# A change to a kernel

A Trainium2 kernel in raw Bass. Each change is traced through the code before it is run; then its result is given, and at the end why.

## The inputs

The reference program's inputs, by name, type and shape:

~~~text
L0_attn_x: float32 [2, 512, 512]
L0_attn_w_qkv: float32 [512, 768]
L0_attn_w_o: float32 [512, 512]
L0_ffn_gate_w: float32 [1792, 512]
L0_ffn_gate_su: float32 [1792, 4]
L0_ffn_gate_sv: float32 [4, 512]
L0_ffn_up_w: float32 [1792, 512]
L0_ffn_up_su: float32 [1792, 4]
L0_ffn_up_sv: float32 [4, 512]
L0_ffn_down_w: float32 [512, 1792]
L0_ffn_down_su: float32 [512, 4]
L0_ffn_down_sv: float32 [4, 1792]
L1_attn_bv_q: float32 [4, 128]
L1_attn_bv_k: float32 [4, 128]
L1_attn_bv_v: float32 [4, 128]
L1_ffn_w1: float32 [1376, 512]
L1_ffn_w3: float32 [1376, 512]
L1_ffn_w2: float32 [512, 1376]
L1_ffn_lora_A1: float32 [16, 512]
L1_ffn_lora_B1: float32 [1376, 16]
L1_ffn_lora_A3: float32 [16, 512]
L1_ffn_lora_B3: float32 [1376, 16]
L1_ffn_lora_A2: float32 [16, 1376]
L1_ffn_lora_B2: float32 [512, 16]
~~~

## The kernel

This version passes the check below. Parts that the changes do not touch are left out, as marked.

~~~python
import concourse.bass as bass
from concourse import mybir
from contextlib import ExitStack
import numpy as np
F32 = mybir.dt.float32
F32R = mybir.dt.float32r
ALU = mybir.AluOpType
ACT = mybir.ActivationFunctionType
AXX = mybir.AxisListType.X
P = 128
B, S, D = 2, 512, 512
T = B * S
NT = T // P
NJ = S // P
NC = D // P
# ... lines 16 to 37 left out
class Norm:
    def __init__(self, nc, ctx, tag, src, dst, need, bank, ident, xT_hi, xT_lo, side="left"):
        sb = lambda n, s, d=F32: ctx.enter_context(nc.sbuf_tensor(f"{tag}_{n}", s, d, side=side))
        sem = lambda n: nc.alloc_semaphore(f"{tag}_{n}")
        self.src, self.dst, self.need, self.bank = src, dst, need, bank
# ... lines 43 to 46 left out
        self.ident, self.xT_hi, self.xT_lo = ident, xT_hi, xT_lo
# ... lines 48 to 69 left out
    def pe_transpose(self, pe, t, bank_used_by):
# ... lines 71 to 73 left out
        for c in range(NC):
            last = pe.transpose(self.bank(t)[:, c * P:(c + 1) * P], self.dst[:, t, c * P:(c + 1) * P], self.ident[:, :])
# ... lines 76 to 89 left out
def stack_lo(dve, stack, raw, left, right, hi_done, value, done):
    dve.wait_ge(hi_done, value)
    for rows, cols in ((slice(64, 96), left), (slice(32, 64), right)):
        if cols.stop > cols.start:
            dve.tensor_tensor(stack[rows, cols], raw[rows, cols], f32(stack[rows, cols]), ALU.subtract).then_inc(done, 1)
# ... lines 95 to 119 left out
        at = D + 2 * o * P
# ... lines 121 to 212 left out
class Down:
# ... lines 214 to 217 left out
        self.n, self.combine, self.bank, self.w_dram, self.lr, self.hid = n, combine, bank, w_dram, lr, hid
# ... lines 219 to 263 left out
    def dve_wlo(self, dve, o):
        if o in self.lo_home:
            dve.wait_ge(*self.lo_home[o])
        dve.wait_ge(self.whi, o + 1)
        dve.tensor_tensor(self.low[o], self.w_eff[:, :], f32(self.high[o]), ALU.subtract).then_inc(self.wlo, 1)
# ... lines 269 to 283 left out
    def pe_chunk(self, pe, b, o):
# ... lines 285 to 289 left out
        for i in range(NJ):
# ... lines 291 to 295 left out
            own = slice(i * P, (i + 1) * P)
# ... lines 297 to 324 left out
def qkv_stage(nc, e, d, att):
    with ExitStack() as ctx:
# ... lines 327 to 334 left out
        lr_raw = e.lr0_raw = sb("lr0_raw", [96, e.lr0.shape[1]])
# ... lines 336 to 342 left out
        norm = Norm(nc, ctx, "norm0", x_sb, x_sb, lambda t: (x_loaded[t], 16), lambda t: e.bank[4 + t % NJ], e.ident,
# ... lines 344 to 346 left out
        lr_in, lr_hi = sem("lr0_loaded"), e.lr0_hi
        lr_lo, products, stored = e.lr0_lo, e.rope_products, e.rope_stored
# ... lines 349 to 357 left out
        def half_of(n, part):
            if pairs[n][1] == 0:
                return e.bank[2 * (n % 2)][KV * FR * part:KV * FR * (part + 1), :]
            return e.bank[bank_of(n, part)][:, :]
        def bank_of(n, part):
            return 2 * (n % 2) + (1 - part if n == 2 else part)
        def sync(sp):
            sp.dma_start(e.ident[:, :], d["ident"]).then_inc(e.ident_in, 16)
# ... lines 366 to 372 left out
            sp.dma_start(lr_raw[:, :], d["lr0"]).then_inc(lr_in, 16)
# ... lines 374 to 376 left out
            def store_pair(n, parts=(0, 1)):
# ... lines 378 to 381 left out
                for part, src in ((0, rot_hi), (1, rot_lo)):
                    if part not in parts:
                        continue
                    for r in range(2):
                        sp.dma_start(dst[part][b, r, :, h0:h0 + nh, :].rearrange("f h s -> h f s"),
# ... lines 387 to 398 left out
            att.last_pair_low = (lo_ready, len(pairs))
# ... lines 400 to 434 left out
        def scalar(act):
# ... lines 436 to 467 left out
            for n in range(len(pairs)):
                if n == 1:
                    stack_hi(act, e.lr0, lr_raw, slice(0, LR0_FIRST), lr_in, 16, lr_hi)
# ... lines 471 to 483 left out
        def vector(dve):
# ... lines 485 to 503 left out
            for n, (b, k) in enumerate(pairs):
# ... lines 505 to 516 left out
                if n == 2:
                    stack_lo(dve, e.lr0, lr_raw, slice(0, D), slice(D, LR0_FIRST), lr_hi, 1, lr_lo)
# ... lines 519 to 523 left out
        def tensor(pe):
            pe.wait_ge(e.ident_in, 16)
            def pair(n):
# ... lines 527 to 532 left out
                for c, r in chunk_first if n == 1 else half_first:
                    own = slice(0, P) if k == 0 else slice(*cols[k][r])
# ... lines 535 to 544 left out
            def value_rows(b):
                own = slice(5 * P, 6 * P)
# ... lines 547 to 550 left out
            def turn_values(b):
                pe.wait_ge(v_rows, b + 1)
                for j in range(NJ):
                    last = pe.transpose(e.bank[6 + b][:, j * P:(j + 1) * P], v_row[:, b, j * P:(j + 1) * P], e.ident[:, :])
                last.then_inc(norm.transposed, 1)
            def identity_products(count):
                for _ in range(count):
                    pe.matmul(e.bank[0][:, 0:P], e.ident[:, :], e.ident[:, :], start=True, stop=True)
# ... lines 559 to 570 left out
            value_rows(0)
            pair(3)
            turn_values(0)
            pe.wait_ge(lr_lo, 2)
            for factor in range(2):
                up.pe_factor(pe, 0, factor)
            pair(4)
            value_rows(1)
            pair(5)
            turn_values(1)
        return Stage(sync, gpsimd, scalar, vector, tensor)
class Ring:
    def __init__(self, banks, first):
        self.banks, self.order, self.done, self.first = banks, {}, [], first
    def place(self, unit, sem, value):
        self.order[unit] = len(self.done)
        self.done.append((sem, value))
    def bank(self, unit):
        return self.banks[self.order[unit] % len(self.banks)]
    def free(self, pe, unit):
        n = self.order[unit] - len(self.banks)
        pe.wait_ge(*(self.done[n] if n >= 0 else self.first[n]))
class UpInRing(Up):
    def place_factor(self, ring, o, k):
        self.ring = ring
        ring.place(("factor", o, k), self.eff[k], o + 1)
    def factor_bank(self, o, k):
        return self.ring.bank(("factor", o, k)) if o else self.first_factors[k]
    def product_bank(self, o, b, k):
        return self.banks[k]
    def pe_factor(self, pe, o, k):
        if o:
            self.ring.free(pe, ("factor", o, k))
        self.gate_and_up(pe, self.factor_bank(o, k), o, k)
    def pe_product(self, pe, o, b, k, c):
        if c == 0:
            if b == 0:
                pe.wait_ge(self.wlo, 2 * o + 2)
            if 2 * o + b == 0:
                pe.wait_ge(*self.first_products)
            if 2 * o + b >= 1:
                pe.wait_ge(self.u if k == 0 else self.h, 2 * o + b)
        last = three_pass(pe, self.product_bank(o, b, k)[:, :], self.w_hi[:, o % 2, c, k, :], self.w_lo[:, o % 2, c, k, :],
                          self.xT_hi[b][:, c, :], self.xT_lo[b][:, c, :],
                          c == 0, c == NC - 1)
        if c == NC - 1:
            last.then_inc(self.mm, 1)
LEAD, EVERY = 4, 3
MAX_PIECES = [(3, h, 1) for h in range(4)] + [(2, h, 1) for h in range(4)] + [(1, 0, 2), (1, 2, 2), (0, 0, 4)]
MAX_END = [1, 2, 3, 4, 5, 6, 7, 8, 10, 12, 16]
MAX_BURST = [(0, 2), (2, 5), (5, 8), (8, 11)]
KEY_PIECES = [(j, i) for i in (3, 2, 1, 0) for j in range(i + 1)]
KEY_BURST = [(0, 2), (2, 5), (5, 8), (8, 10)]
KEYS = len(KEY_PIECES)
BLOCK_OF = {(j, i): sum(NJ - m for m in range(j)) + i - j for j, i in KEY_PIECES}
HIGH_AT, LOW_AT = 3, 0
BURSTS = 4 * (GROUPS + 1)
def burst_after(step):
    t, left = divmod(step - LEAD, EVERY)
    return t if left == EVERY - 1 and 0 <= t <= BURSTS else None
def factor_before(step):
    o, r = divmod(step, 16)
    first = (EVERY - 1 + LEAD - 16 * o) % EVERY
    return (o + 1, (r - first) // EVERY) if o + 1 < CH0 and r in (first, first + EVERY) else None
LATE_PAIR_HI_AT, LATE_PAIR_LO_AT = {6: 4, 8: 5}, {8: 4, 12: 5}
# ... lines 636 to 642 stand in the diff
DOWN_COMBINE, DOWN_HI, DOWN_LO = {212: 0, 215: 1, 218: 2}, {213: 0, 216: 1, 219: 2}, {213: 0, 216: 1, 219: 2}
HIDDEN_HI, HIDDEN_LO = {214: 0, 217: 1}, {215: 0, 218: 1}
def attention_stage(nc, e, d):
    with ExitStack() as ctx:
        sb = lambda n, s, dt=F32: ctx.enter_context(nc.sbuf_tensor(n, s, dt))
        sem = lambda n: nc.alloc_semaphore(n)
        up = UpInRing(nc, ctx, "up0", CH0, (ALU.mult, 1.0, ALU.mult), e.bank[0:2], d["w_gate_up0"], e.xT_hi, e.xT_lo, e.lr0,
                      e.hid, e.up0_raw)
        qst = sb("q_stack", [64 + STK, 2, REP, S], F32R)
        kst = sb("k_stack", [64 + STK, 2, S], F32R)
        pt = sb("probs", [P, KEYS, REP, P])
        att = sb("att_T", [P, 2, S])
        rmax = sb("row_max", [P, 2, 2, REP])
        negm = sb("minus_max", [P, 2, 2, REP])
        negrow = sb("minus_max_rows", [2 * REP, 2, P], F32R)
        lrd_raw = e.hid[0:96, 10:13, :].rearrange("p o t -> p (o t)")[:, 0:CH0 * P + D]
        lrd_hi, lrd_lo = sem("lrd0_hi"), sem("lrd0_lo")
        ones = sem("k_ones")
        stk = [sem(f"stack_loaded{n}") for n in range(4)]
        s1_mm, reduced = sem("max_scores_mm"), sem("maxima")
        neg_done, neg_mm, neg_copied = sem("minus_max_ready"), sem("minus_max_mm"), sem("minus_max_copied")
        neg_row = [sem(f"minus_max_row{i}") for i in range(NJ)]
        s2_mm, exp_done, masked, pv_mm, att_out = (sem("scores_mm"), sem("exp_done"), sem("masked"), sem("pv_mm"),
                                                   sem("att_out"))
        att_stored = [sem("att_stored0"), sem("att_stored1")]
        LOADS = 16 * 6
        def rows_of(g):
            return 64 * (g % 2), (g // 2) % 2
        def stages_of(t):
            n, k = divmod(t, 4)
            return dict(maxima=n if n < GROUPS else None, keys=n - 1 if 1 <= n <= GROUPS else None, at=k,
                        values=n - 2 if k == 0 and n >= 2 else None,
                        high=n if k == HIGH_AT and n < GROUPS else None,
                        low=n - 1 if k == LOW_AT and 1 <= n <= GROUPS else None)
        wide = Ring([e.bank[4], e.bank[3], e.bank[2]], [(up.eff[0], 1), (e.rope_products, 16), (e.rope_products, 24)])
        narrow = Ring(e.bank[5:8], [(up.eff[1], 1), (e.v_out, 1), (e.v_out, 2)])
        up.first_factors, up.first_products = e.bank[4:6], (e.rope_products, 20)
        for step in range(STEPS):
            if factor_before(step):
                up.place_factor(wide, *factor_before(step))
            if burst_after(step) is not None:
                s = stages_of(burst_after(step))
                if s["values"] is not None:
                    narrow.place(("values", s["values"]), att_out, s["values"] + 1)
                if s["maxima"] is not None:
                    for p in range(*MAX_BURST[s["at"]]):
                        wide.place(("maxima", s["maxima"], p), reduced, NJ * REP * s["maxima"] + MAX_END[p])
                if s["keys"] is not None:
                    for p in range(*KEY_BURST[s["at"]]):
                        narrow.place(("keys", s["keys"], p), exp_done, KEYS * s["keys"] + p + 1)
                if s["high"] is not None:
                    narrow.place(("minus_max", s["high"], 1), neg_copied, 2 * s["high"] + 1)
                if s["low"] is not None:
                    wide.place(("minus_max", s["low"], 0), neg_copied, 2 * s["low"] + 2)
        row_ring = [wide, narrow]
        def load_stack(sp, g):
            b, kv = g // KV, g % KV
            r, slot = rows_of(g)
            if g == 0:
                sp.wait_ge(ones, 4)
            if g == KV:
                for pair in e.rope_stored:
                    sp.wait_ge(pair, 192)
            if g >= 4:
                sp.wait_ge(s2_mm, KEYS * (g - 3))
            qh, ql, kh, kl = (x[b].rearrange("r f h s -> (r f) h s") for x in (e.q_hi, e.q_lo, e.k_hi, e.k_lo))
            qs = lambda x: x[:, REP * kv:REP * (kv + 1), :]
            for part, (q, k) in enumerate(((qh, kh), (qh, kl), (ql, kh))):
                at = slice(r + part * HD, r + (part + 1) * HD)
                sp.dma_start(f32(qst[at, slot, :, :]), qs(q)).then_inc(stk[g % 4], 16)
                sp.dma_start(f32(kst[at, slot, :]), k[:, kv, :]).then_inc(stk[g % 4], 16)
        def key_ones(pool):
            for g in range(4):
                r, slot = rows_of(g)
                pool.memset(f32(kst[r:r + STK, slot, :]), 1.0).then_inc(ones, 1)
            pool.wait_ge(ones, 4)
        def row_near(step):
            for near in range(step - 2, step + EVERY + 1):
                s = stages_of(burst_after(near)) if burst_after(near) is not None else {}
                if s.get("high") is not None:
                    return neg_row[2], 16 * (s["high"] + 1)
                if s.get("low") is not None:
                    return neg_row[0], 16 * (s["low"] + 1)
        def sync(sp):
            def store(g):
                sp.wait_ge(att_out, g + 1)
                sp.dma_start(e.att_dram[g // KV, g % KV], att[:, g % 2, :]).then_inc(att_stored[g % 2], 16)
            for step in range(STEPS):
                if factor_before(step - 1) and factor_before(step - 1)[1] == 1:
                    o = factor_before(step - 1)[0] + 1
                    if 2 < o < CH0:
                        if row_near(step):
                            sp.wait_ge(*row_near(step))
                        up.sp_load(sp, o)
                    if o == 6:
                        sp.wait_ge(e.lr0_lo, 2 + len(LR0_REST))
                        sp.dma_start(lrd_raw, d["lrd0"]).then_inc(e.lrd0_in, 16)
                    if o >= CH0 - 1:
                        first = 2 * (o - CH0 + 1)
                        sp.wait_ge(up.eff[1], o)
                        for chunk in range(first, first + 2):
                            e.down0.sp_load(sp, chunk)
                if burst_after(step) is not None and burst_after(step) % 4 == 0:
                    n = burst_after(step) // 4
                    if 2 <= n <= GROUPS:
                        store(n - 2)
                    if 3 <= n + 2 < GROUPS:
                        sp.wait_ge(neg_row[2], 16 * n)
                        load_stack(sp, n + 2)
                if burst_after(step - 2) is not None and burst_after(step - 2) in LATE_STORE:
                    n = LATE_STORE[burst_after(step - 2)]
                    sp.wait_ge(neg_row[0], 16 * (n + 1))
                    stage.store_late_pair(*LATE_PAIR[n])
            store(GROUPS - 1)
        def gpsimd(pool):
            def mask_keys(g, p):
                j, i = KEY_PIECES[p]
                if i == j:
                    pool.wait_ge(exp_done, KEYS * g + p + 1)
                    diag = pt[:, BLOCK_OF[j, i], :, :]
                    pool.affine_select(out=diag, in_=diag, compare_op=ALU.is_ge, fill=0.0, base=0,
                                       pattern=[[0, REP], [1, P]], channel_multiplier=-1).then_inc(masked, 1)
            for step in range(STEPS):
                if step in HIDDEN_LO:
                    e.down0.pool_hlo(pool, 0, HIDDEN_LO[step])
                if factor_before(step):
# ... lines 769 to 774 stand in the diff
                        for p in range(*KEY_BURST[s["at"]]):
                            mask_keys(s["keys"], p)
        def scalar(act):
            def minus_max_row(g, half):
                r, slot = rows_of(g)
                act.wait_ge(neg_mm, 2 * g + 2 - half)
                if g >= 1:
                    act.wait_ge(neg_row[2 * half], 16 * g)
                    act.wait_ge(neg_row[2 * half + 1], 16 * g)
                act.activation(negrow[:, half, :], row_ring[half].bank(("minus_max", g, half))[0:2 * REP, 0:P],
                               ACT.Copy).then_inc(neg_copied, 1)
                act.wait_ge(neg_copied, 2 * g + 2 - half)
                if g >= 4:
                    act.wait_ge(s2_mm, KEYS * (g - 3))
                row_out(g, 2 * half + 1)
            def row_out(g, i):
                r, slot = rows_of(g)
                act.dma_start(f32(qst[r + STK - 1:r + STK, slot, :, i * P:(i + 1) * P]),
                              f32(negrow[REP * (i % 2):REP * (i % 2 + 1), i // 2, :])).then_inc(neg_row[i], 16)
            def exp_piece(g, p):
                act.wait_ge(s2_mm, KEYS * g + p + 1)
                if p == 0 and g == 0:
                    act.wait_ge(*stage.last_pair_low)
                if p == 0 and g >= 1:
                    act.wait_ge(pv_mm, g)
                act.activation(pt[:, BLOCK_OF[KEY_PIECES[p]], :, :],
                               narrow.bank(("keys", g, p))[:, :].rearrange("p (h s) -> p h s", h=REP),
                               ACT.Exp).then_inc(exp_done, 1)
            def evacuate(g):
                act.wait_ge(pv_mm, g + 1)
                if g >= 2:
                    act.wait_ge(att_stored[g % 2], 16 * (g // 2))
                act.activation(att[:, g % 2, :], narrow.bank(("values", g))[:, :], ACT.Copy).then_inc(att_out, 1)
            for step in range(STEPS):
                if step in DOWN_HI:
                    e.down0.act_whi(act, DOWN_HI[step])
                if step in HIDDEN_HI:
                    e.down0.act_hhi(act, 0, HIDDEN_HI[step])
                if step in LR0_HI_AT:
                    own = LR0_REST[LR0_HI_AT[step]]
                    act.activation(e.lr0[:, own], e.lr0_raw[:, own], ACT.Copy).then_inc(e.lr0_hi, 1)
                if step in LRD0_HI_AT:
                    stack_hi(act, e.lrd0, lrd_raw, LRD0_PARTS[LRD0_HI_AT[step]], e.lrd0_in, 16, lrd_hi)
                if factor_before(step):
                    up.act_hi(act, *factor_before(step))
                if step % 16 in (4, 12):
                    up.act_tanh(act, step // 16, step % 16 // 8)
                if step in LATE_PAIR_HI_AT:
                    stage.act_late_pair(LATE_PAIR_HI_AT[step])
                if burst_after(step) is not None:
                    s = stages_of(burst_after(step))
                    if s["values"] is not None:
                        evacuate(s["values"])
                    if s["keys"] is not None:
                        for p in range(*KEY_BURST[s["at"]]):
                            exp_piece(s["keys"], p)
                    for half, g in ((0, s["low"]), (1, s["high"])):
                        if g is not None:
                            minus_max_row(g, half)
                            row_out(g, 2 * half)
        def vector(dve):
            def maxima(g, p):
                i, h, nh = MAX_PIECES[p]
                dve.wait_ge(s1_mm, 11 * g + p + 1)
                if p == 0 and g >= 1:
                    dve.wait_ge(neg_done, 2 * g)
                w = (i + 1) * P
                for n in range(nh):
                    own = wide.bank(("maxima", g, p))[:, n * w:(n + 1) * w]
                    dve.tensor_tensor_reduce(out=own, in0=own,
                                             in1=e.mask[:, S - w:S], scale=1.0, scalar=NEG, op0=ALU.add, op1=ALU.max,
                                             accum_out=rmax[:, i // 2, i % 2, h + n:h + n + 1]).then_inc(reduced, 1)
            def negate(g, half):
                dve.wait_ge(reduced, NJ * REP * g + (8 if half else 16))
                if g >= 1:
                    dve.wait_ge(neg_mm, 2 * g - half)
                dve.tensor_scalar(negm[:, half], rmax[:, half], -1.0, None, ALU.mult).then_inc(neg_done, 1)
            dve.wait_ge(e.mask_in, 16)
            for step in range(STEPS):
                o, r = divmod(step, 16)
                if step in DOWN_COMBINE:
                    e.down0.dve_combine(dve, DOWN_COMBINE[step])
# ... lines 857 to 862 stand in the diff
                    left, right = (slice(0, 0), LRD0_PARTS[part]) if part == 0 else (LRD0_PARTS[part], slice(0, 0))
                    stack_lo(dve, e.lrd0, lrd_raw, left, right, lrd_hi, part + 1, lrd_lo)
                if factor_before(step):
                    up.dve_combine(dve, *factor_before(step))
                if r == 0 and o >= 1:
                    up.dve_hidden(dve, o - 1, 1)
                if r in (5, 13):
                    up.dve_gate(dve, o, r // 8)
                if r == 8:
                    up.dve_hidden(dve, o, 0)
                if burst_after(step) is not None:
                    s = stages_of(burst_after(step))
                    if s["maxima"] is not None:
                        for p in range(*MAX_BURST[s["at"]]):
                            maxima(s["maxima"], p)
                        if s["at"] >= 2:
                            negate(s["maxima"], 3 - s["at"])
            up.dve_hidden(dve, CH0 - 1, 1)
        def tensor(pe):
            def max_scores(g, p):
                r, slot = rows_of(g)
                if p == 0:
                    pe.wait_ge(stk[g % 4], LOADS * (g // 4 + 1))
                K = slice(r, r + STK - 1)
                i, h, nh = MAX_PIECES[p]
                wide.free(pe, ("maxima", g, p))
                w = (i + 1) * P
                bank = wide.bank(("maxima", g, p))
                for n in range(nh):
                    last = pe.matmul(bank[:, n * w:(n + 1) * w], qst[K, slot, h + n, i * P:(i + 1) * P], kst[K, slot, 0:w],
                                     start=(n == 0), stop=(n == nh - 1), skip_group_check=True)
                last.then_inc(s1_mm, 1)
            def minus_max(g, half):
                pe.wait_ge(neg_done, 2 * g + 2 - half)
                row_ring[half].free(pe, ("minus_max", g, half))
                pe.transpose(row_ring[half].bank(("minus_max", g, half))[0:2 * REP, 0:P],
                             negm[:, half].rearrange("p i h -> p (i h)"), e.ident[:, :]).then_inc(neg_mm, 1)
            def key_scores(g, p):
                r, slot = rows_of(g)
                j, i = KEY_PIECES[p]
                if j == 0:
                    pe.wait_ge(neg_row[i], 16 * (g + 1))
                narrow.free(pe, ("keys", g, p))
                K = slice(r, r + STK)
                pe.matmul(narrow.bank(("keys", g, p))[:, :], kst[K, slot, j * P:(j + 1) * P], qst[K, slot, :, i * P:(i + 1) * P],
                          start=True, stop=True).then_inc(s2_mm, 1)
            def values(g):
                pe.wait_ge(masked, NJ * (g + 1))
                narrow.free(pe, ("values", g))
                b, kv = g // KV, g % KV
                pe.wait_ge(e.v_out, b + 1)
                bank = narrow.bank(("values", g))
                for j in range(NJ):
                    own = slice(BLOCK_OF[j, j], BLOCK_OF[j, j] + NJ - j)
                    for h in range(REP):
                        last = pe.matmul(bank[32 * h:32 * (h + 1), j * P:], e.v[:, b, j, kv, :], pt[:, own, h, :],
                                         start=(j == 0), stop=(j == NJ - 1), skip_group_check=True)
                last.then_inc(pv_mm, 1)
            for step in range(STEPS):
                if factor_before(step) and factor_before(step)[0] in (2, 5, 8, 11) and factor_before(step)[1] == 0:
                    pe.wait_ge(e.lr0_lo, 3 + (factor_before(step)[0] - 2) // 3)
                if step == min(DOWN_FACTOR):
                    pe.wait_ge(lrd_lo, len(LRD0_PARTS))
                if step in DOWN_FACTOR:
                    e.down0.pe_factor(pe, DOWN_FACTOR[step])
# ... lines 928 to 943 left out
        stage = Stage(sync, gpsimd, scalar, vector, tensor)
        stage.up, stage.load_stack, stage.key_ones, stage.att_stored = up, load_stack, key_ones, att_stored
        stage.before_down = dict(
# ... lines 947 to 951 left out
        return stage
def down0_stage(nc, e, d, attention, small):
    with ExitStack() as ctx:
        sb = lambda n, s, dt=F32: ctx.enter_context(nc.sbuf_tensor(n, s, dt))
        sem = lambda n: nc.alloc_semaphore(n)
        down = e.down0 = Down0(nc, ctx, "down0", CH0, (ALU.mult, 1.0, ALU.mult), e.bank, d["w_down0"], e.lrd0, e.hid, False,
                               e.down0_raw, small, (2, 3, 0, 1, 4, 5, 6, 7))
        before = attention.before_down
        down.factor_free, down.hidden = before["factor_free"], before["hidden"]
        down.hi_home, down.lo_home = before["hi_home"], before["lo_home"]
        down.bank_free = {1: (down.eff, 2), **before["bank_free"]}
# ... lines 963 to 975 left out
        rden_s, bc_mm, att_n = sem("rden_ready"), sem("broadcast_mm"), sem("att_normalised")
        a_hi_s, a_lo_s, o_mm = sem("att_hi_ready"), sem("att_lo_ready"), sem("att_out_mm")
        UNITS = [(b, c) for b in range(B) for c in range(NC)]
        bv = sb("bv", [3 * 32, P])
        sign, bind = sb("bind_sign", [3 * 32, P]), sb("bind", [3 * 32, P])
        alpha = sb("alpha", [3 * 32, 1])
        cols = sb("bind_cols", [P, 2 * 32])
        bv_in, bstep, b_t, vrow_st, vrow_in = (sem("bv_in"), sem("bind_steps"), sem("bind_transposed"), sem("v_row_stored"),
                                               sem("v_row_in"))
        e.vrow_in = vrow_in
        BIND_STEPS = 8
        norm = e.norm1
        def sync(sp):
            def load_att(n):
                b, c = UNITS[n]
# ... lines 991 to 997 left out
            for o in range(4, CH0):
                down.sp_load(sp, o)
                if o == 5:
# ... lines 1001 to 1003 left out
                    for b in range(B):
                        for copy in (slice(2 * b * HEADS, (2 * b + 1) * HEADS), slice((2 * b + 1) * HEADS, (2 * b + 2) * HEADS)):
# ... lines 1006 to 1008 left out
                if 6 <= o < 6 + len(UNITS):
# ... lines 1010 to 1015 left out
            sp.wait_ge(bc_mm, len(UNITS))
# ... lines 1017 to 1021 left out
            sp.wait_ge(bstep, BIND_STEPS)
            sp.dma_start(e.vrow_dram, bind[64:64 + H1, :]).then_inc(vrow_st, 16)
# ... lines 1024 to 1026 left out
        def gpsimd(pool):
            def att_low(n):
                b, c = UNITS[n]
# ... lines 1030 to 1054 left out
        def scalar(act):
            def att_half(n):
                b, c = UNITS[n]
                act.wait_ge(att_n, n + 1)
                if n >= 2:
                    pb, pc = UNITS[n - 2]
# ... lines 1061 to 1074 left out
                    down.act_whi(act, ahead)
                if o == 3:
                    act.wait_ge(sel_in, 16)
                    act.activation(sel[:, :, :], sel_raw[:, :, :], ACT.Copy).then_inc(sel_s, 1)
                if o == 5:
                    act.wait_ge(recip, 2)
                    act.activation(rden[:, :], den[:, :], ACT.Copy).then_inc(rden_hi, 1)
                if CH0 - 4 <= o < CH0 - 2:
                    wo_half(2 * (o - CH0 + 4))
                    wo_half(2 * (o - CH0 + 4) + 1)
                if o == CH0 - 3:
                    att_half(0)
                    att_half(1)
            down.act_hhi(act, 1, 0)
            down.act_hhi(act, 1, 1)
            for c in range(2, NC):
                att_half(c)
            layer1 = e.layer1
            for o in range(2, CH0):
                down.act_hhi(act, 1, o)
                if o == 4:
                    for t in range(NJ):
                        norm.act_std(act, t)
                if o == 5:
                    layer1.act_first_factors(act)
                if o == 6:
                    act.wait_ge(vrow_in, 16)
                    for t in range(NJ):
                        norm.act_hi(act, t)
                if o in (6, 7):
                    att_half(NC + o - 6)
                if o == 8:
                    for k in range(2):
                        layer1.up.act_hi(act, 0, k)
                if o in (10, 11):
                    layer1.up.act_hi(act, 1, o - 10)
                if o == 11:
                    att_half(NC + 2)
                if o == 12:
                    layer1.act_key(act, 0)
            layer1.act_value(act, 0)
            att_half(NC + 3)
            for t in range(NJ, NT - 1):
                norm.act_std(act, t)
            act.wait_ge(down.full, NT)
            norm.act_hi(act, NJ)
            norm.act_hi(act, NJ + 1)
            norm.act_std(act, NT - 1)
            norm.act_hi(act, NJ + 2)
        def vector(dve):
            def normalise(n):
                b, c = UNITS[n]
                dve.wait_ge(bc_mm, n + 1)
                dve.wait_ge(att_in[b], 16 * 2 * NC)
                dve.tensor_tensor(att[:, b, c, :], att[:, b, c, :], e.bank[6 + n % 2][:, :],
                                  ALU.mult).then_inc(att_n, 1)
            for o in range(down.AHEAD, CH0):
                down.dve_combine(dve, o)
                if o in (6, 7):
                    half = slice(S // 2 * (o - 6), S // 2 * (o - 5))
                    if o == 6:
                        dve.wait_ge(den_in, 64)
                    dve.reciprocal(den[:, half], den[:, half]).then_inc(recip, 1)
                if o == 8:
                    dve.wait_ge(rden_hi, 1)
# ... lines 1140 to 1148 stand in the diff
                dve.tensor_tensor(wo_lo[:, c, :], down.w_raw[:, (CH0 + c) % 4, :], f32(wo_hi[:, c, :]),
                                  ALU.subtract).then_inc(wo_lo_s, 1)
                normalise(NC + c)
            steps = [0]
            def step(ins):
                ins.then_inc(bstep, 1)
                steps[0] += 1
                dve.wait_ge(bstep, steps[0])
            dve.wait_ge(bv_in, 16)
            step(dve.tensor_scalar(sign[:, :], bv[:, :], 0.0, 2.0, ALU.is_ge, ALU.mult))
            step(dve.tensor_scalar(sign[:, :], sign[:, :], -1.0, None, ALU.add))
            step(dve.tensor_tensor(bind[:, :], bv[:, :], sign[:, :], ALU.mult))
            step(dve.reduce_sum(alpha[:, :], bind[:, :], axis=AXX))
            step(dve.tensor_scalar(bind[:, :], sign[:, :], alpha[:, 0:1], None, ALU.mult))
            step(dve.tensor_scalar(bind[:, :], bind[:, :], 1.0 / P, None, ALU.mult))
            step(dve.tensor_tensor(bind[:, :], bind[:, :], bv[:, :], ALU.subtract))
            step(dve.tensor_tensor(bind[:, :], bind[:, :], bv[:, :], ALU.add))
            dve.wait_ge(b_t, 1)
            step(dve.tensor_copy(cols[:, :], e.bank[6][:, 0:2 * 32]))
            step(dve.tensor_tensor(e.qk[:, :], cols[:, 0:H1], cols[:, 32:32 + H1], ALU.mult))
            def total(t):
                dve.wait_ge(down.full, t + 1)
                dve.tensor_tensor(res[:, t, :], res[:, t, :], down.acc(t)[:, :], ALU.add).then_inc(e.sum0, 1)
            dve.wait_ge(res_in, 16)
            for t in range(NJ):
                total(t)
                norm.dve_stats(dve, t)
            dve.wait_ge(a_lo_s, NC)
            for t in range(NJ):
                norm.dve_norm(dve, t)
            layer1 = e.layer1
            layer1.dve_first_factors(dve)
            for t in range(NJ):
                norm.dve_lo(dve, t)
            dve.wait_ge(down.hlo, CH0 + 4)
            for o in range(2):
                for k in range(2):
                    layer1.up.dve_combine(dve, o, k)
            dve.wait_ge(down.hlo, CH0 + 10)
            layer1.dve_key(dve, 0)
            layer1.dve_key_lo(dve, 0)
            layer1.dve_value_lo(dve, 0)
            for t in range(NJ, NT):
                total(t)
                norm.dve_stats(dve, t)
                if t == NJ:
                    dve.wait_ge(a_lo_s, len(UNITS))
                if t < NT - 1:
                    norm.dve_norm(dve, t)
            norm.dve_lo(dve, NJ)
            norm.dve_norm(dve, NT - 1)
            norm.dve_lo(dve, NJ + 1)
            norm.dve_lo(dve, NJ + 2)
        def tensor(pe):
            def broadcast(n):
                b, c = UNITS[n]
                if n == 0:
                    pe.wait_ge(sel_s, 1)
                    pe.wait_ge(rden_s, B)
                if n >= 2:
                    pe.wait_ge(att_n, n - 1)
                pe.matmul(e.bank[6 + n % 2][:, :], sel[:, n, :], rden[:, :], start=True, stop=True).then_inc(bc_mm, 1)
            def wo_tile(b, c, i):
                n, own = NC * b + c, slice(i * P, (i + 1) * P)
                return three_pass(pe, down.acc(NJ * b + i)[:, :], a_hi[:, n % 2, own], a_lo[:, n % 2, own],
                                  wo_hi[:, c, :], wo_lo[:, c, :], False, c == NC - 1)
            for o in range(CH0):
                down.pe_chunk(pe, 0, o)
                if 7 <= o < 7 + NC + 2:
                    broadcast(o - 7)
            for c in range(NC):
                if c >= 1 and NC + c + 1 < len(UNITS):
                    broadcast(NC + c + 1)
                pe.wait_ge(a_lo_s, c + 1)
                pe.wait_ge(wo_lo_s, c + 1)
                for i in range(NJ):
# ... lines 1225 to 1235 stand in the diff
                for i in range(NJ):
                    last = wo_tile(1, c, i)
                last.then_inc(o_mm, 1)
            for o in range(CH0 - 2):
                down.pe_chunk(pe, 1, o)
                if o == 4:
                    pe.wait_ge(e.sum0, NJ)
                    for t in range(NJ):
# ... lines 1244 to 1252 stand in the diff
                    k = CH0 + o
                    if i == 0:
                        pe.wait_ge(down.hlo, k + 1)
                    three_pass(pe, down.acc(NJ + i)[:, :], down.h_hi[:, k % 2, own], down.h_lo[:, k % 2, own],
                               down.high[o], down.low[o], False, False)
                for c in range(NC - 2, NC):
                    if i == 0:
                        pe.wait_ge(a_lo_s, NC + c + 1)
                    last = wo_tile(1, c, i)
                last.then_inc(down.full, 1)
                if i >= 2:
                    norm.pe_transpose(pe, NJ + i - 2, -1)
        return Stage(sync, gpsimd, scalar, vector, tensor)
U_STEPS = 22
SCORES_AT = [0, 4, 8, 12]
TANH_AT, MASK_AT, HI_AT, LO_AT = 1, 2, 3, 4
VALUES1_AT = [6, 10, 14, 18]
ROWS_AT, TURN_AT = 19, 21
LR1_FIRST = D + 4 * P
LRD1_PARTS = [slice(CH1 * P, CH1 * P + D)] + [slice(352 * n, 352 * (n + 1)) for n in range(4)]
LRD1_HI_AT, LRD1_LO_AT = {42: 0, 70: 1, 86: 2, 108: 3, 130: 4}, {44: 0, 72: 1, 88: 2, 110: 3, 132: 4}
LR1_REST = [slice(LR1_FIRST + 576 * n, LR1_FIRST + 576 * (n + 1)) for n in range(4)]
LR1_HI_AT, LR1_LO_AT = {6: 0, 8: 1, 10: 2, 12: 3}, {7: 0, 9: 1, 11: 2, 13: 3}
DOWN1_FACTOR, DOWN1_COMBINE = {161: 0, 164: 1, 173: 2}, {162: 0, 165: 1, 174: 2}
DOWN1_HI, DOWN1_LO = {163: 0, 166: 1, 175: 2}, {163: 0, 166: 1, 175: 2}
HIDDEN1_HI, HIDDEN1_LO = {168: 0, 170: 1}, {169: 0, 171: 1}
def layer1_stage(nc, e, d):
    with ExitStack() as ctx:
        sb = lambda n, s, dt=F32: ctx.enter_context(nc.sbuf_tensor(n, s, dt))
        sem = lambda n: nc.alloc_semaphore(n)
        norm, units = e.norm1, [(b, h) for b in range(B) for h in range(H1)]
        NL = D + 2 * CH1 * P
        FIRST = LR1_FIRST
        TRANSPOSE_AT, HI_OF, LO_OF = {1: NT - 2, 3: NT - 1}, {3: NT - 1}, {4: NT - 1}
        lr1 = sb("lr1", [96, NL], F32R)
        e.lrd1 = sb("lrd1", [96, CH1 * P + D], F32R)
        sb("down0_h_lo_kept", [P, 640])
        up = Up(nc, ctx, "up1", CH1, (ALU.mult, 2.0, ALU.add), e.bank[0:3] + e.bank[7:8], d["w_gate_up1"], norm.xT_hi, norm.xT_lo, lr1, None,
                e.up1_raw)
        up.first_factors = e.bank[0:4]
        lr_in, lr_hi, lr_lo = sem("lr1_loaded"), sem("lr1_hi"), sem("lr1_lo")
        lrd_in = sem("lrd1_loaded")
        xk = sb("xk_scaled", [P, S])
        xk_hi = sb("xk_hi", [P, 2, S], F32R)
        xk_lo = sb("xk_lo", [P, 2, S], F32R)
        vt = sb("v_scaled", [P, NJ, P])
        v_hi = sb("v1_hi", [P, 2, NJ, P], F32R)
        v_lo = sb("v1_lo", [P, 2, NJ, P], F32R)
        th = sb("weights1_T", [P, 2, S])
        a_hi = sb("weights1_hi", [P, 2, S], F32R)
        a_lo = sb("weights1_lo", [P, 2, S], F32R)
        e.hid1 = up.hid = sb("hidden1", [P, CH1, T])
        raw = e.hid1[0:96, :, :].rearrange("p o t -> p (o t)")
        lrd_raw = raw[:, CH1 * T - CH1 * P - D:]
        rest_raw = raw[:, CH1 * T - CH1 * P - D - (NL - FIRST):CH1 * T - CH1 * P - D]
        x_sum, k_s, k_hi_s, k_lo_s = sem("xk_sum"), sem("xk_ready"), sem("xk_hi_ready"), sem("xk_lo_ready")
        v_s, v_hi_s, v_lo_s = sem("v1_ready"), sem("v1_hi_ready"), sem("v1_lo_ready")
        sc_mm, th_s, mask_s = sem("scores1_mm"), sem("tanh1_ready"), sem("masked1")
        a_hi_s, a_lo_s, pv_mm, acc_s = sem("weights1_hi_ready"), sem("weights1_lo_ready"), sem("values1_mm"), sem("attention1_added")
        rows_s, turned = sem("attention1_rows_copied"), sem("attention1_turned")
        att_rows = e.den[:, 0:S]
        def width(j):
            return S - j * P
        def dve_key(dve, n):
            b, h = units[n]
# ... lines 1318 to 1397 left out
        def pe_turn(pe, n):
            pe.wait_ge(rows_s, n + 1)
            pe.wait_ge(*((acc_s, n) if n >= 1 else (norm.lo, NT)))
            for i in range(NJ):
                last = pe.transpose(e.bank[6][:, i * P:(i + 1) * P], att_rows[:, i * P:(i + 1) * P], e.ident[:, :])
# ... lines 1403 to 1475 left out
        def vector(dve):
            for o in range(CH1):
                for r in range(16):
# ... lines 1479 to 1486 left out
                    if step in LRD1_LO_AT:
                        part = LRD1_LO_AT[step]
                        left, right = (slice(0, 0), LRD1_PARTS[part]) if part == 0 else (LRD1_PARTS[part], slice(0, 0))
                        stack_lo(dve, e.lrd1, lrd_raw, left, right, lr_hi, part + 3 + len(LR1_REST), lr_lo)
# ... lines 1491 to 1506 left out
                    if step in DOWN1_LO:
                        e.down1.dve_wlo(dve, DOWN1_LO[step])
# ... lines 1509 to 1538 left out
        stage = Stage(sync, gpsimd, scalar, vector, tensor)
        up.down_factor_read = None
        stage.up, stage.pool_value, stage.act_value, stage.dve_value_lo = up, pool_value, act_value, dve_value_lo
        stage.dve_key, stage.act_key, stage.dve_key_lo = dve_key, act_key, dve_key_lo
        stage.act_first_factors, stage.dve_first_factors, stage.pe_first_factors = (act_first_factors, dve_first_factors,
                                                                                     pe_first_factors)
        stage.before_down = dict(
# ... lines 1546 to 1550 left out
        return stage
def down1_stage(nc, e, d, out, layer1):
    with ExitStack() as ctx:
        sem = lambda n: nc.alloc_semaphore(n)
        before = layer1.before_down
        down = e.down1 = Down1(nc, ctx, "down1", CH1, (ALU.mult, 2.0, ALU.add), e.bank, d["w_down1"], e.lrd1, e.hid1, True,
                               e.down1_raw, None, (3, 4, 1, 5, 2, 7, 0, 6))
        down.factor_free, down.hidden = before["factor_free"], before["hidden"]
        down.hi_home, down.lo_home, down.bank_free = before["hi_home"], before["lo_home"], before["bank_free"]
# ... lines 1560 to 1580 left out
        def vector(dve):
            for o in range(down.AHEAD, CH1):
                down.dve_combine(dve, o)
                down.dve_wlo(dve, o)
# ... lines 1585 to 1593 left out
def build(nc, d, out):
    e = Env()
    with ExitStack() as ctx:
# ... lines 1597 to 1601 left out
        e.bank = [ctx.enter_context(nc.psum_tensor(f"bank{n}", [P, 512], F32)) for n in range(8)]
        e.ident = sb("ident", [P, P])
# ... lines 1604 to 1612 left out
        with ExitStack() as layer0, ExitStack() as to_down1:
            e.lrd0 = holder(layer0, "left")("lrd0", [96, CH0 * P + D], F32R)
            with ExitStack() as to_up0:
                sb0 = holder(to_up0, "right")
                e.lr0 = sb0("lr0", [96, D + 2 * CH0 * P], F32R)
# ... lines 1618 to 1621 left out
                e.lr0_lo, e.rope_products, e.v_out = sem("lr0_lo"), sem("rope_prod_ready"), sem("v_ready")
                e.lr0_hi, e.lrd0_in = sem("lr0_hi"), sem("lrd0_loaded")
# ... lines 1624 to 1636 left out
            with ExitStack() as to_up1:
# ... lines 1638 to 1640 left out
                e.norm1 = Norm(nc, to_up1, "norm1", e.acc, e.xn, lambda t: (e.sum0, t + 1),
                               lambda t: e.bank[t], e.ident, None, None, "right")
# ... lines 1643 to 1652 left out
                with nc.Block() as block:
                    @block.sync
                    def _(sp):
                        for stage in stages:
                            stage.sync(sp)
                    @block.gpsimd
                    def _(pool):
                        for stage in stages:
                            stage.gpsimd(pool)
                    @block.scalar
                    def _(act):
                        for stage in stages:
                            stage.scalar(act)
                    @block.vector
                    def _(dve):
                        for stage in stages:
                            stage.vector(dve)
                    @block.tensor
                    def _(pe):
                        for stage in stages:
                            stage.tensor(pe)
# ... lines 1674 to 1683 left out
    for k, at, left, own in ((0, 0, gate_left, gate_right), (1, up_at, up_left, up_right)):
# ... lines 1685 to 1697 left out
def _padded(a, shape):
    out = np.zeros(shape, a.dtype)
    out[tuple(slice(0, n) for n in a.shape)] = a
    return out
def kernel(**inputs):
# ... lines 1703 to 1710 left out
    bind = np.zeros((96, P), np.float32)
    for n, name in enumerate(("q", "k", "v")):
        bind[32 * n:32 * n + H1] = i[f"L1_attn_bv_{name}"]
    cos, sin = _rope_tables()
    after = np.arange(P)[None, :] > np.arange(P)[:, None]
# ... lines 1716 to 1724 left out
    arrays = {
# ... lines 1726 to 1729 left out
        "ident": np.eye(P, dtype=np.float32),
# ... lines 1731 to 1735 left out
        "lr0": _gate_and_up(i["L0_ffn_gate_sv"], i["L0_ffn_up_sv"], i["L0_ffn_gate_su"].T, i["L0_ffn_up_su"].T, CH0),
# ... lines 1737 to 1739 left out
        "binders": bind,
# ... lines 1741 to 1747 left out
~~~

## The check

Each version is built for the chip and then run in the instruction-level simulator with its race detector on. The run must end, and the outputs must be finite and agree with the reference within bounds. A version can fail by a data race, a semaphore race, a deadlock, NaN or inf, wrong values, a read of memory that it has not written, or a refusal by the build. The simulator fills memory that was never written with NaN and refuses most reads of bytes that still belong to an earlier tile.

## Change 1, to the kernel above

~~~diff
--- before.py
+++ after.py
@@ -636,7 +636,7 @@
 LATE_STORE, LATE_PAIR = {5: 0, 9: 1, 13: 2}, [(4, (0,)), (4, (1,)), (5, (0, 1))]
 LR0_FIRST = D + 4 * P
 LR0_REST = [slice(LR0_FIRST + 6 * n * P, LR0_FIRST + 6 * (n + 1) * P) for n in range(4)]
-LR0_HI_AT, LR0_LO_AT = {9: 0, 22: 1, 38: 2, 54: 3}, {10: 0, 23: 1, 41: 2, 55: 3}
+LR0_HI_AT, LR0_LO_AT, LR0_LO_ON_POOL_AT = {9: 0, 22: 1, 38: 2, 54: 3}, {23: 1, 41: 2, 55: 3}, {13: 0}
 LRD0_PARTS = [slice(CH0 * P, CH0 * P + D)] + [slice(448 * n, 448 * (n + 1)) for n in range(4)]
 LRD0_HI_AT, LRD0_LO_AT = {88 + 16 * n: n for n in range(5)}, {90 + 16 * n: n for n in range(5)}
 DOWN_FACTOR = {211: 0, 214: 1, 217: 2}
@@ -769,6 +769,11 @@
                     up.pool_lo(pool, *factor_before(step))
                 if step in LATE_PAIR_LO_AT:
                     stage.pool_late_pair(LATE_PAIR_LO_AT[step])
+                if step in LR0_LO_ON_POOL_AT:
+                    part = LR0_LO_ON_POOL_AT[step]
+                    pool.wait_ge(*stage.last_pair_low)
+                    stack_lo(pool, e.lr0, e.lr0_raw, slice(0, 0), LR0_REST[part], e.lr0_hi, part + 2, e.lr0_lo)
+                    pool.wait_ge(e.lr0_lo, part + 3)
                 if burst_after(step) is not None:
                     s = stages_of(burst_after(step))
                     if s["keys"] is not None:
@@ -857,6 +862,7 @@
                 if step in DOWN_LO:
                     e.down0.dve_wlo(dve, DOWN_LO[step])
                 if step in LR0_LO_AT:
+                    dve.wait_ge(e.lr0_lo, LR0_LO_AT[step] + 2)
                     stack_lo(dve, e.lr0, e.lr0_raw, slice(0, 0), LR0_REST[LR0_LO_AT[step]], e.lr0_hi, LR0_LO_AT[step] + 2, e.lr0_lo)
                 if step in LRD0_LO_AT:
                     part = LRD0_LO_AT[step]
@@ -1140,9 +1146,9 @@
                     for b in range(B):
                         low = slice((2 * b + 1) * HEADS, (2 * b + 2) * HEADS)
                         dve.tensor_tensor(rden[low, :], den[low, :], f32(rden[low, :]), ALU.subtract).then_inc(rden_s, 1)
-                down.dve_wlo(dve, o)
                 if o >= CH0 - 3:
                     normalise(o - CH0 + 3)
+                down.dve_wlo(dve, o)
             normalise(NC - 1)
             for c in range(NC):
                 dve.wait_ge(wo_hi_s, c + 1)
@@ -1225,11 +1231,12 @@
                     last = wo_tile(0, c, i)
                     if c == NC - 1:
                         last.then_inc(down.full, 1)
+                    if (c, i) == (NC - 1, 2):
+                        pe.wait_ge(att_n, len(UNITS))
+                        pe.wait_ge(bstep, BIND_STEPS)
+                        pe.transpose(e.bank[6][:, 0:64], bind[0:64, :], e.ident[0:64, 0:64]).then_inc(b_t, 1)
                 if c < NC - 1:
                     last.then_inc(o_mm, 1)
-            pe.wait_ge(att_n, len(UNITS))
-            pe.wait_ge(bstep, BIND_STEPS)
-            pe.transpose(e.bank[6][:, 0:64], bind[0:64, :], e.ident[0:64, 0:64]).then_inc(b_t, 1)
             pe.wait_ge(bstep, BIND_STEPS + 1)
             def wo_chunk(c):
                 pe.wait_ge(a_lo_s, NC + c + 1)
@@ -1244,9 +1251,8 @@
                         norm.pe_transpose(pe, t, -1)
                 if o == 6:
                     e.layer1.pe_first_factors(pe)
-                if o == 9:
-                    wo_chunk(0)
-            wo_chunk(1)
+                if o in (9, 10):
+                    wo_chunk(o - 9)
             for i in range(NJ):
                 own = slice(i * P, (i + 1) * P)
                 for o in range(CH0 - 2, CH0):
~~~

### Trace

1. Hunks in order.
 - Constants: part 0 leaves `LR0_LO_AT` (step 10) and enters `LR0_LO_ON_POOL_AT` at step 13.
 - `gpsimd` of attention: gains `stack_lo` on `e.lr0`/`e.lr0_raw`, with waits on `last_pair_low`, `lr0_hi` and `lr0_lo`.
 - `vector` of attention: gains a wait on `lr0_lo` before parts 1 to 3.
 - `vector` of down0: `normalise` moves ahead of `dve_wlo` for the last three o.
 - `tensor` of down0: the bind transpose (bank 6, `b_t`) moves between two tiles at c=3.
 - `tensor` of down0: `wo_chunk(1)` moves from after chunk 11 to after chunk 10.

2. Counts on `lr0_lo`. The qkv call passes `slice(0, D), slice(D, LR0_FIRST)`, both non-empty, so it makes two increments. Each rest part passes `slice(0, 0)` as left, so only rows 32 to 64 are written, with one increment. Part 0 takes the count to 3, and parts 1 to 3 take it to 4, 5 and 6. PE waits `3 + (factor_before(step)[0] - 2) // 3`, and SP waits `2 + len(LR0_REST)` = 6. The totals agree.

3. Can different increments meet a wait? If DVE's part 1 raised the count before Pool's part 0, PE's wait for 3 would pass without part 0. The added `dve.wait_ge(e.lr0_lo, LR0_LO_AT[step] + 2)` asks for 3 at step 23, so DVE cannot make an increment until Pool's has arrived. At steps 41 and 55 it asks for 4 and 5, which are DVE's own earlier increments.

4. Can Pool's increment stand in for one of qkv's two in PE's `pe.wait_ge(lr_lo, 2)`? That wait precedes `up.pe_factor(pe, 0, factor)` in PE order. Pool's new block first waits for `lr0_hi` 2. That comes from ACT step 9, after ACT's `act_hi` of factors (1,0) and (1,1), which follow from `factor_before(0)` and `factor_before(3)`. Those factors are PE products issued after the wait. The inner waits of `act_hi` are left out, but it needs the combined factor as its input. The order runs PE wait, factor, combine, ACT, Pool.

5. Operands of the new Pool instruction. It covers partitions 32 to 63 in SBUF, with no PSUM operand; all three operands start at partition 32. The columns are 1024 to 1791, which are chunks 2 to 4, since `at = D + 2 * o * P` gives 1024 for o=2. The high part comes from ACT step 9, `act.activation(e.lr0[:, own], ...)`, the second `lr0_hi` increment, and the wait is part + 2 = 2. ACT had already waited for the raw load through `lr_in`. Reading and rewriting rows 32 to 63 in one elementwise instruction stays within each lane.

6. Pool neighbours. At step 12 comes `pool_late_pair(5)`, and at 13 `pool.wait_ge(*stage.last_pair_low)`. The Trainium skill warns, on its GPSIMD page, that consecutive Pool instructions are no barrier between Q7 cores; the wait here settles the preceding late-pair work. `last_pair_low` is set in qkv's `sync`, which the block traces before any `gpsimd`. After the new instruction, `pool.wait_ge(e.lr0_lo, part + 3)` waits for 3, its own completion.

7. Does the later read of `lr0_raw` meet a new owner of those bytes? Its placement is not printed. Parts 1 to 3 are read up to step 55 and SP waits for `lr0_lo` 6 before the `lrd_raw` load. For `pt`, the first `exp_piece` follows key scores at t=4, step 6+12 = 18. At step 18 PE first waits for `lr0_lo` 3, since `factor_before(18)` is (2,0): r=2, first=(6-16)%3=2. So exp writes are behind Pool's read. Small DVE outputs after old step 10, such as `negm`, have unprinted addresses; nothing printed shows an overlap.

8. Deadlock around step 13? Pool needs ACT step 9 and its own late pairs. `mask_keys` begins at step 18. PE first needs Pool's part at 18, and DVE at 23. ACT up to step 9 needs nothing from those later points. No cycle shows.

9. `normalise` before `dve_wlo`. At DVE o=11, `normalise(0)` needs `bc_mm` 1, issued after `pe_chunk(0, 7)`, which needs low parts only through 7. At o=12, `normalise(1)` needs the broadcast after chunk 8. At o=13, `normalise(2)` needs `broadcast(2)` after chunk 9, whose `pe.wait_ge(att_n, n - 1)` asks 1, already met. Thus the delayed low parts 11, 12 and 13 are not wanted by what delays them. `broadcast(4)` after chunk 11 waits for `att_n` 3, from DVE o=13. `broadcast(5)` after chunk 12 waits for 4, from `normalise(NC - 1)`, which comes after `dve_wlo(13)`; that low part needs ACT's high part only. `att_in[0]` needs SP's loads for units 0 to 3, at o=6 to 9, in front of later weight loads; their inner waits are left out.

10. The bind transpose after tile (3,2). `att_n` 8 needs `normalise(7)`, whose `broadcast(7)` is issued at c=2 (NC+c+1=7), earlier on PE. The DVE lines from there to `BIND_STEPS` wait for `wo_hi_s`, `bc_mm`, `att_in`, `bv_in` and `bstep`, none for tile (3,3) or `down.full`. `total(0)`, which waits for `down.full`, stands after `b_t`. So holding back tile 3 closes no loop.

11. Bank 6 at the transpose. Its last broadcast is unit 6, read by `normalise(6)`, covered by `att_n` 8. Tile (0,3,3) then writes `acc(3)` while DVE copies bank 6. The order tuple `(2, 3, 0, 1, 4, 5, 6, 7)` suggests bank 1, but the definition of `acc` is left out. In support, tile accumulators 0 to 3 must coexist with broadcasts in banks 6 and 7 throughout the first half, so bank 6 cannot be one. `pe.wait_ge(bstep, BIND_STEPS + 1)` still precedes `pe_chunk(1, 0)`. `last` is not rebound, so `down.full` gets its four increments.

12. `wo_chunk(1)` at o=10. It waits for `a_lo_s` 6, so for `att_half(5)`, at ACT o=7 after `act_hhi(act, 1, 7)`, well ahead of PE chunk 10. `att_half(5)` reuses unit 3's slot, finished in the first half. Pool's place for `att_low(5)` is left out. It would have to follow the chunk 13 low part for a hang, since chunk 12's low part needs at most the slot released by chunk 10. ACT's early position makes that unlikely. `att_half(6)` at ACT o=11 waits for unit 4, still issued at o=9. Accumulation continues with start false either way; order of addition alone changes. The `o_mm` sequence is the same.

13. Weighing. No printed line leads to a failure. The riskiest new access is Pool's write to `e.lr0` rows 32 to 63, with two engines sharing `lr0_lo`. It is closed by the added DVE wait for 3 and PE's wait at step 18. The remaining doubt is an unseen Pool order for `att_low(5)` or an unseen neighbour of `lr0_raw`. The forecast is that the check will pass.

Verdict before the run: it passes the check (chance of passing: 85 in 100).

### Result

The version passed the check. It also gave the right result on a Trainium2 chip.

## Why change 1 passed

A near version failed with a data race:

~~~text
RaceCondition: Serialization hazard (Pool instruction with Q7 core 2 reading SBUF partitions 32-47 then Pool instruction with Q7 core 0 reading SBUF partitions 32-47): the earlier instruction is Pool instruction #36 and engine Pool is only synchronized with Pool instructions through #32 when the current instruction issues; two Q7 cores both reading, or both writing, the same 16 SBUF partitions at the same time can corrupt data and hang the Pool engine (seen on trn2 hardware). Make the Pool engine wait for the earlier instruction's completion before it issues the current one.
Earlier instruction:
[cut]
~~~

From that version to this one:

~~~diff
--- before.py
+++ after.py
@@ -772,5 +772,7 @@
                 if step in LR0_LO_ON_POOL_AT:
                     part = LR0_LO_ON_POOL_AT[step]
+                    pool.wait_ge(*stage.last_pair_low)
                     stack_lo(pool, e.lr0, e.lr0_raw, slice(0, 0), LR0_REST[part], e.lr0_hi, part + 2, e.lr0_lo)
+                    pool.wait_ge(e.lr0_lo, part + 3)
                 if burst_after(step) is not None:
                     s = stages_of(burst_after(step))
~~~

The easiest place to break was Pool's new subtraction at step 13. `stack_lo(pool, ...)` works on `slice(32, 64)`. Q7 cores are counted from the operand's start partition, so its core 0 serves partitions 32 to 47. In a Pool instruction that starts at partition 0, core 2 serves them.

The near version's message reports that pair: core 2 reading 32-47 in #36, then core 0 reading 32-47, with Pool synchronized only through #32. The later instruction is likely the `stack_lo` subtraction. The earlier is likely the late-pair work from `LATE_PAIR_LO_AT` step 12, the nearest Pool work in front; its body is not printed.

The message states the rule: two cores may not both read, or both write, the same 16 partitions unordered, and the engine must wait for completion. The GPSIMD page adds that consecutive Pool instructions are no barrier between cores.

`pool.wait_ge(*stage.last_pair_low)`, missing in the near version, makes Pool wait for the last pair's low part. `pool.wait_ge(e.lr0_lo, part + 3)` waits for count 3, Pool's own increment, before `pool_lo` at step 18. No run with only one of the two waits is shown. PE's wait for `lr0_lo` 3 before factor (2,0) may already order that second neighbour.

The chip run gave the right result; the simulator pass alone would not show that.

The trace in hindsight. Step 6 decided it, quoting both Pool waits. It closed them under the stale-read warning, though; the near version's message concerns two cores reading the same partitions. Step 5's start at partition 32 was never joined to the core numbering, and step 13, which named Pool's write to `e.lr0` as the riskiest new access, wrongly took the DVE and PE waits on `lr0_lo` as enough to close it. Those waits order other engines; the hazard in the message lies between two Pool instructions, and Pool's own waits close it.

One false step: step 4, "Pool's new block first waits for `lr0_hi` 2". The block first waits for `last_pair_low`; the `lr0_hi` wait is inside `stack_lo`.

Step 9's "needs ACT's high part only" is unproven: `dve_wlo` also waits on `lo_home` where o is listed.

Steps 7, 8, 11 and 12 leaned on left-out lines: `lr0_raw`'s neighbours, inner waits, `acc`, and the place of `att_low(5)`. The pass shows none of these broke in the runs.

To carry over. When an elementwise instruction starting at partition 32 moves onto Pool, number its Q7 cores from that start, compare them with neighbouring Pool instructions on the same partitions, and look for a completion wait on each side.
